# A change to a kernel

A Trainium2 kernel in raw Bass. Each change is traced through the code before it is run; then its result is given, and at the end why.

## The inputs

The reference program's inputs, by name, type and shape:

~~~text
x: float32 [4, 256, 128]
ctx_1024: float32 [4, 256, 128]
mask_BxSxS2_ik0: int32 [4, 256, 256]
L0_xattn_w_q: float32 [128, 128]
L0_xattn_w_k: float32 [128, 128]
L0_xattn_w_v: float32 [128, 128]
L0_xattn_w_o: float32 [128, 128]
L0_xattn_b_o: float32 [128]
L0_ffn_gate_w: float32 [32, 128]
L0_ffn_gate_bias: float32 [32]
L0_ffn_expert_gate: float32 [32, 64, 128]
L0_ffn_expert_up: float32 [32, 64, 128]
L0_ffn_expert_down: float32 [32, 128, 64]
L0_ffn_shared_gate: float32 [128, 128]
L0_ffn_shared_up: float32 [128, 128]
L0_ffn_shared_down: float32 [128, 128]
~~~

## The kernel

This version passes the check below. Parts that the changes do not touch are left out, as marked.

~~~python
from contextlib import ExitStack
import numpy as np
import concourse.bass as bass
from concourse import mybir
F32 = mybir.dt.float32
F32R = mybir.dt.float32r
BF16 = mybir.dt.bfloat16
I32 = mybir.dt.int32
ALU = mybir.AluOpType
ACT = mybir.ActivationFunctionType
AX = mybir.AxisListType
P = 128
B, S, D = 4, 256, 128
H, DK = 16, 8
T = B * S
NC = T // P
QC = S // P
PAIRS = H // 2
PARTS = 3
BLOCKS = 6
STACK = BLOCKS * DK
STACKM = STACK + PARTS
HALFP = P // 2
VW = 32
VSLOT = VW // 2
E, I = 32, 64
NG, GE = 4, 8
TOPK = 8
FF = E * I + 2 * I
NI = FF // P
HALF = T // 2
HC = HALF // P
MASKED = -float(2**30)
QSCALE = float(1.0 / np.sqrt(np.float32(DK)))
EPS = 1e-5
ROUTED_SCALING = 2.5
# ... lines 37 to 49 stand in the diff
        def sb_twice(first, then):
            with ExitStack() as early:
                before = [early.enter_context(nc.sbuf_tensor(*t)) for t in first]
            return before, [sb(*t) for t in then]
        def psum(name, shape, dt=F32):
            return ctx.enter_context(nc.psum_tensor(name, shape, dt))
        def sem(name):
            return ctx.enter_context(nc.semaphore(name))
        x_sb = sb("x_sb", [P, NC, D], F32)
# ... lines 59 to 61 left out
        id_sb = sb("id_sb", [P, P], F32)
        idb_sb = sb("idb_sb", [P, P], BF16)
        m_sb = sb("m_sb", [P, 2, B, QC, S], I32)
        mq_sb, mt_sb = m_sb[:, 0], m_sb[:, 1]
        biasq = sb("biasq", [P, B, QC, S], BF16)
        biast = sb("biast", [P, B, QC, S], BF16)
        top_bias = sb("top_bias", [P, NC], F32)
        any_key = sb("any_key", [P, NC], F32)
        stats = sb("stats", [P, NC, 6], F32)
        mean_var = sb("mean_var", [P, NC, 2], F32)
        vareps = sb("vareps", [P, NC], F32)
        rstd = sb("rstd", [P, NC], F32)
        rs = sb("rs", [P, NC], F32)
        minus_half = sb("minus_half", [P, NC], F32)
        xn = sb("xn", [P, NC, D], F32)
        xnT = sb("xnT", [P, T], F32)
        stack = sb("stack", [P, PAIRS, 2, T], BF16)
        vs = sb("vs", [P, NC, H, VW], F32)
        def vs_of(u):
            return vs[:, :, :, :].rearrange("p c (g u j) w -> p (c g) u j w", u=2, j=4)[:, :, u]
        top = sb("top", [P, B, QC, H], F32)
        top_rest = sb("top_rest", [P, QC, H], F32)
        ntop = sb("ntop", [P, QC, PARTS, H], BF16)
        ntopT = sb("ntopT", [PARTS * H, 2, S], BF16)
        (prob,), (gate, gu, hid, hidh, hidl) = sb_twice(
# ... lines 87 to 98 stand in the diff
        onT = sb("onT", [P, S], F32)
        stats2 = sb("stats2", [P, NC, 6], F32)
        mean_var2 = sb("mean_var2", [P, NC, 2], F32)
        vareps2 = sb("vareps2", [P, NC], F32)
        rstd2 = sb("rstd2", [P, NC], F32)
        xn2 = xn
        x1 = xnT[:, :].rearrange("p (c d) -> p c d", d=D)
        xh = sb("xh", [P, T], F32R)
        xl = sb("xl", [P, T], F32R)
        gw_sb = sb("gw_sb", [P, E], F32)
        gwh = sb("gwh", [P, E], F32R)
        gwl = sb("gwl", [P, E], F32R)
        gb_sb = sb("gb_sb", [P, E], F32)
        w_sb = sb("w_sb", [P, FF], F32)
        wgh = sb("wgh", [P, FF], F32R)
        wgl = sb("wgl", [P, FF], F32R)
        wuh = sb("wuh", [P, FF], F32R)
# ... lines 116 to 122 stand in the diff
        gscore = sb("gscore", [P, HC, 10], F32)
        gbest = sb("gbest", [P, HC, 8], F32)
        gtake = sb("gtake", [P, HC, 8], F32)
        gleft = sb("gleft", [P, HC, 10], F32)
        gmask = sb("gmask", [P, HC, NG], F32)
        cmask = sb("cmask", [P, HC, E], F32)
        ebest = sb("ebest", [P, HC, 8], F32)
        eleft = sb("eleft", [P, HC, E], F32)
# ... lines 131 to 139 stand in the diff
        o_ps = psum("o_ps", [P, 512])
        m_ps = psum("m_ps", [P, 512])
        m_psb = m_ps[:, :].bitcast(BF16)
        d_xrest, d_ctxrest = sem("loaded_x_rest"), sem("loaded_ctx_rest")
        d_x, d_wq, d_wk, d_wv, d_wo = (sem(f"loaded_{n}") for n in ("x", "wq", "wk", "wv", "wo"))
# ... lines 145 to 151 stand in the diff
        m_out = [sem(f"maxima_in_dram{b}") for b in range(B)]
        m_in = [sem(f"maxima_loaded{b}") for b in range(B)]
        pool_set = sem("pool_set")
        bo_added = sem("bo_added")
        biasq_ready = sem("biasq_ready")
        biast_ready = sem("biast_ready")
# ... lines 158 to 174 left out
        p_ready = sem("p_ready")
        pv_done = sem("pv_done")
        oT_ready = sem("oT_ready")
        m_written = sem("m_written")
        m_read = sem("m_read")
# ... lines 180 to 183 left out
        rstd2_ready = sem("rstd2_ready")
        xn2_ready = sem("xn2_ready")
        xh_ready, xl_ready = sem("xh_ready"), sem("xl_ready")
        w_rounded = sem("w_rounded")
# ... lines 188 to 196 stand in the diff
        wd_split = sem("wd_split")
        down_done = sem("down_done")
        yT_ready = sem("yT_ready")
        stored = sem("stored")
        uses = [("xnT", 0), ("xnT", 1), ("ntop", 0), ("xnT", 2), ("xnT", 3)]
        for b in range(B):
            if b == B - 1:
                uses += [("eneg", 0)]
            if b >= 1:
                uses += [("o", b - 1, 1), ("on", b - 1), ("proj", b - 1)]
# ... lines 207 to 220 stand in the diff
            return t_ps[:, 0, 0:KSPANS[i][1]]
        def q_place(b):
            return t_ps[:, 0 if b == B - 1 else 1, 0:S]
        block = ctx.enter_context(nc.Block())
        @block.sync
        def _(sp):
            xv = x.rearrange("(c p) d -> p c d", p=P)
            sp.dma_start(x_sb[:, 0:QC, :], xv[:, 0:QC, :]).then_inc(d_x, 16)
            sp.dma_start(mq_sb[:, 0, :, :], maskq[0].rearrange("(c p) k -> p c k", p=P)).then_inc(d_mq[0], 16)
            sp.dma_start(wk_sb[:, :], wkT).then_inc(d_wk, 16)
            sp.dma_start(ctxT_sb[:, 0:S], ctxT[:, 0:S]).then_inc(d_ctx, 16)
            sp.dma_start(id_sb[:, :], ident).then_inc(d_id, 16)
            sp.dma_start(wq_sb[:, :], wqT).then_inc(d_wq, 16)
            sp.dma_start(x_sb[:, QC:NC, :], xv[:, QC:NC, :]).then_inc(d_xrest, 16)
            def to_dram(which, parts, span, part, count, block, times, out):
                t0, n = span
                src = parts[:, part:part + count, t0:t0 + n]
                if times > 1:
                    src = src.broadcast_to([P, times, n])
                sp.dma_start(qk_dram[block:block + count * times, :, which, t0:t0 + n].rearrange("c r t -> r c t"),
                             src).then_inc(out, 16)
            def k_to_dram(i):
                sp.wait_ge(k_low, i + 1)
                for block, count in ((0, 3), (3, 2), (5, 1)):
                    to_dram(1, kp, KSPANS[i], 0, count, block, 1, k_out[i])
            def q_to_dram(i):
                sp.wait_ge(q_high, 2 * i + 1)
                to_dram(0, qp, QSPANS[i], 0, 1, 0, 3, q_out[i])
                sp.wait_ge(q_high, 2 * i + 2)
                to_dram(0, qp, QSPANS[i], 1, 1, 3, 2, q_out[i])
                sp.wait_ge(q_low, i + 1)
                to_dram(0, qp, QSPANS[i], 2, 1, 5, 1, q_out[i])
            def stacks_back(b):
                t0, n = QSPANS[b]
                sp.wait_ge(k_out[span_of(b)], 48)
                sp.wait_ge(q_out[b], 48)
                src = qk_dram.rearrange("c (d j p) w t -> j (c d) (p w) t", d=DK, j=2)
                for j in range(2):
                    sp.dma_start(stack[HALFP * j:HALFP * j + STACK, :, :, t0:t0 + n].rearrange("r p w t -> r (p w) t"),
                                 src[j, :, :, t0:t0 + n]).then_inc(stack_in[b], 16)
            sp.dma_start(wv_sb[:, :], wvT).then_inc(d_wv, 16)
            sp.dma_start(idb_sb[:, :], identb).then_inc(d_idb, 16)
            k_to_dram(0)
            sp.dma_start(ctxT_sb[:, S:T], ctxT[:, S:T]).then_inc(d_ctxrest, 16)
            sp.dma_start(mq_sb[:, 1, :, :], maskq[1].rearrange("(c p) k -> p c k", p=P)).then_inc(d_mq[1], 16)
# ... lines 266 to 270 left out
            for b in range(B):
                sp.wait_ge(ntopT_ready, b + 1)
                sp.dma_start(m_dram[b], ntopT[:, b % 2, :]).then_inc(m_out[b], 16)
                sp.wait_ge(m_out[b], 16)
                src = m_dram[b].rearrange("(c p j) t -> j c p t", c=PARTS, j=2)
                for j in range(2):
                    sp.dma_start(stack[HALFP * j + STACK:HALFP * j + STACKM, :, 0, b * S:(b + 1) * S],
                                 src[j]).then_inc(m_in[b], 16)
                if b == 0:
                    k_to_dram(2)
# ... lines 281 to 289 stand in the diff
            nc.gpsimd.memset(minus_half[:, :], -0.5).then_inc(pool_set, 1)
            pool.wait_ge(pool_set, 1)
            for n, (a, e) in enumerate(((0, QC), (QC, NC))):
                pool.wait_ge(var_ready, n + 1)
# ... lines 294 to 302 left out
            pool.wait_ge(biasq_ready, 2)
            for b in range(2, B):
                pool.wait_ge(d_mq[b], 16)
                nc.gpsimd.tensor_scalar(biasq[:, b, :, :], mq_sb[:, b, :, :], 0.0, MASKED,
                                        ALU.is_equal, ALU.mult).then_inc(biasq_ready, 1)
            pool.dma_start(w_sb[:, :], wgT).then_inc(d_wg, 16)
            for b in range(B):
                pool.wait_ge(d_mt[b], 16)
                nc.gpsimd.tensor_scalar(biast[:, b, :, :], mt_sb[:, b, :, :], 0.0, MASKED,
                                        ALU.is_equal, ALU.mult).then_inc(biast_ready, 1)
            pool.dma_start(bo_sb[:, :], bo.partition_broadcast(P)).then_inc(d_bo, 16)
            pool.dma_start(wo_sb[:, :], woT).then_inc(d_wo, 16)
            pool.dma_start(gw_sb[:, :], gwT).then_inc(d_gw, 16)
            pool.dma_start(gb_sb[:, :], gbias.partition_broadcast(P)).then_inc(d_gb, 16)
            pool.wait_ge(d_bo, 16)
            pool.wait_ge(xn_ready, NC)
            for c in range(NC):
                last = nc.gpsimd.tensor_tensor(xb_sb[:, c, :], x_sb[:, c, :], bo_sb[:, :], ALU.add)
            last.then_inc(bo_added, 1)
            pool.wait_ge(d_gw, 16)
            nc.gpsimd.tensor_copy(gwh[:, :], gw_sb[:, :]).then_inc(gw_split, 1)
            pool.wait_ge(gw_split, 1)
            nc.gpsimd.tensor_tensor(gwl[:, :], gw_sb[:, :], gwh[:, :].bitcast(F32), ALU.subtract).then_inc(gw_split, 1)
            def rstd2_step(b):
                pool.wait_ge(var2_ready, b + 1)
                cs = slice(QC * b, QC * b + QC)
                nc.gpsimd.tensor_tensor(rstd2[:, cs], vareps2[:, cs], minus_half[:, cs], ALU.pow).then_inc(rstd2_ready, 1)
            for r, (hi, lo) in enumerate(((wgh, wgl), (wuh, wul))):
                pool.wait_ge(w_rounded, PIECES * (r + 1))
                nc.gpsimd.tensor_tensor(lo[:, :], w_sb[:, :], hi[:, :].bitcast(F32), ALU.subtract).then_inc(w_split, 1)
                if r == 0:
                    pool.wait_ge(m_in[1], 32)
                    pool.wait_ge(w_split, 1)
                    pool.dma_start(w_sb[:, :], wuT).then_inc(d_wu, 16)
# ... lines 337 to 343 stand in the diff
            nc.gpsimd.tensor_tensor(wdl[:, :, :], wd_sb[:, :, :], wdh[:, :, :].bitcast(F32),
                                    ALU.subtract).then_inc(wd_split, 1)
            rstd2_step(2)
            for k in range(2 * NI):
# ... lines 348 to 350 left out
                nc.gpsimd.tensor_tensor(hidl[:, k % PART_RING, :], hid[:, k % 3, :],
                                        hidh[:, k % PART_RING, :].bitcast(F32), ALU.subtract).then_inc(hidl_ready, 1)
        @block.tensor
        def _(pe):
            def m_use(*key):
                n = use(*key)
                if n:
                    pe.wait_ge(m_read, n)
            def k_proj(i):
# ... lines 360 to 363 left out
                nc.tensor.matmul(k_place(i), wk_sb[:, :], ctxT_sb[:, t0:t0 + n],
                                 start=True, stop=True).then_inc(k_ps, 1)
            def x_transposes(i):
# ... lines 367 to 369 left out
                for c in range(n // P):
                    last = nc.tensor.transpose(m_ps[:, c * P:(c + 1) * P], xn[:, t0 // P + c, :], id_sb[:, :])
                last.then_inc(m_written, 1)
# ... lines 373 to 385 left out
            def v_proj(i):
                pe.wait_ge(v_ready if i else d_wv, 2 * i if i else 16)
                for c in range(4):
                    last = nc.tensor.matmul(o_ps[:, c * P:(c + 1) * P],
                                            ctxT_sb[:, (4 * i + c) * P:(4 * i + c + 1) * P], wv_sb[:, :],
                                            start=True, stop=True)
                last.then_inc(v_ps, 1)
            def scores(n):
# ... lines 394 to 398 left out
                if p == 0:
                    pe.wait_ge(biasq_ready, b + 1)
# ... lines 401 to 404 left out
                for c in range(QC):
                    for j in range(2):
                        rows = slice(HALFP * j, HALFP * j + STACK)
                        last = nc.tensor.matmul(s_ps[:, r + j, c * S:(c + 1) * S],
# ... lines 409 to 411 left out
                last.then_inc(s_ready, 1)
            def scores_t(n):
                b, p = pair_col[n]
                t0 = b * S
                if n == 0:
                    pe.wait_ge(k_rest, len(KSPANS))
                    pe.wait_ge(q_rest, B)
                    pe.wait_ge(d_ones, 32)
                if p == 0:
                    pe.wait_ge(biast_ready, b + 1)
                    pe.wait_ge(m_in[b], 32)
                def mask(j):
                    if n >= 1:
                        pe.wait_ge(p_ready, 2 * n - 1 + j)
# ... lines 426 to 445 left out
            def pv(q):
                b, g, u = q // 4, q // 2 % 2, q % 2
                pe.wait_ge(p_ready, 4 * q + 4)
# ... lines 449 to 453 left out
                for c in range(QC):
                    for j in range(4):
                        n = 2 * q + j // 2
                        last = nc.tensor.matmul(o_ps[VW * j:VW * (j + 1), g * S:(g + 1) * S],
# ... lines 458 to 460 left out
                                                skip_group_check=True)
                last.then_inc(pv_done, 1)
            def ntop_transpose(b):
                m_use("ntop", b)
                pe.wait_ge(ntop_ready, b + 1)
                for c in range(QC):
                    last = nc.tensor.transpose(m_psb[0:PARTS * H, c * P:(c + 1) * P], ntop[:, c, :, :], idb_sb[:, :])
                last.then_inc(m_written, 1)
            def o_transpose(b, half):
                m_use("o", b, half)
                pe.wait_ge(oT_ready, 2 * b + half + 1)
                for c in range(QC):
                    last = nc.tensor.transpose(m_ps[:, c * P:(c + 1) * P], oT[:, half, c * P:(c + 1) * P], id_sb[:, :])
                last.then_inc(m_written, 1)
            def on_transpose(b):
                m_use("on", b)
                pe.wait_ge(o_ready, 2 * b + 2)
                for c in range(QC):
                    last = nc.tensor.transpose(m_ps[:, c * P:(c + 1) * P], o_sb[:, QC * b + c, :], id_sb[:, :])
                last.then_inc(m_written, 1)
            def out_proj(b):
# ... lines 482 to 485 left out
                for c in range(QC):
                    last = nc.tensor.matmul(m_ps[:, c * P:(c + 1) * P], onT[:, c * P:(c + 1) * P], wo_sb[:, :],
                                            start=True, stop=True)
                last.then_inc(m_written, 1)
            def xn2_transpose(b):
                m_use("xn2T", b)
                pe.wait_ge(xn2_ready, b + 1)
                for c in range(QC):
                    last = nc.tensor.transpose(m_ps[:, c * P:(c + 1) * P], xn2[:, QC * b + c, :], id_sb[:, :])
                last.then_inc(m_written, 1)
            def logits(b):
                m_use("logit", b)
# ... lines 498 to 500 left out
                t = slice(b * S, (b + 1) * S)
                out = m_ps[0:E, 0:S]
# ... lines 503 to 505 left out
            def eneg_transpose(f):
                m_use("eneg", f)
                pe.wait_ge(eneg_ready, 2 * f + 2)
                for c in range(HC):
                    last = nc.tensor.transpose(m_ps[:, c * E:(c + 1) * E],
                                               eneg[0:E, (HC * f + c) * P:(HC * f + c + 1) * P], id_sb[0:E, 0:E])
# ... lines 512 to 521 stand in the diff
            def residual(f):
                if f == 0:
                    pe.wait_ge(oT_ready, 2 * B)
                else:
                    m_use("wT", 1)
                    pe.wait_ge(m_read, use("wT", 1) + 1)
                pe.wait_ge(x1_ready, 2 * f + 2)
                for c in range(HC):
# ... lines 530 to 539 stand in the diff
                    pe.wait_ge(w_split, 2)
                for r, (hi, lo, ready, free) in enumerate(((wgh, wgl, g_ready, gate_ready),
                                                           (wuh, wul, u_ready, gu_ready))):
                    if k >= 2:
                        pe.wait_ge(free, k - 1)
                    out = s_ps[:, 2 * r + k % 2, :]
# ... lines 546 to 574 stand in the diff
            k_proj(0)
            pe.wait_ge(d_id, 16)
            x_transposes(0)
            pe.wait_ge(d_wq, 16)
# ... lines 579 to 597 left out
            for n in range(NP):
                b, p = pair_col[n]
                if n >= 1 and n + AHEAD < NP:
# ... lines 601 to 611 left out
                    on_transpose(b - 1)
                if b >= 1 and p == 3:
                    out_proj(b - 1)
                if p == 4 and b + 1 < B:
# ... lines 616 to 631 stand in the diff
                     6: lambda: xn2_transpose(B - 1), 7: lambda: logits(B - 1), 8: lambda: eneg_transpose(1),
                     NI - 1: lambda: w_transpose(1), NI: lambda: residual(1)}
# ... lines 634 to 640 stand in the diff
        @block.scalar
        def _(act):
            def high_part(i, ps, place, span, parts, high, scale):
                t0, n = span
                act.wait_ge(ps, i + 1)
                nc.scalar.activation(parts[:, 0, t0:t0 + n], place, ACT.Copy, scale=scale).then_inc(high, 1)
            def mid_part(i, span, parts, high, rest_ready, rest):
                t0, n = span
                act.wait_ge(rest_ready, i + 1)
                nc.scalar.activation(parts[:, 1, t0:t0 + n], rest[:, 0:n], ACT.Copy).then_inc(high, 1)
            def v_copy(i):
                act.wait_ge(v_ps, i + 1)
                for u in range(2):
                    src = o_ps[:, :].rearrange("p (c u j d) -> p c u j d", u=2, j=4, d=DK)[:, :, u]
                    nc.scalar.activation(vs_of(u)[:, 8 * i:8 * i + 8, :, u * VSLOT:u * VSLOT + DK], src,
                                         ACT.Copy).then_inc(v_ready, 1)
            def xnT_copy(i):
                t0, n = QSPANS[i]
                act.wait_ge(m_written, use("xnT", i) + 1)
                nc.scalar.activation(xnT[:, t0:t0 + n], m_ps[:, 0:n], ACT.Copy).then_inc(m_read, 1)
                act.wait_ge(m_read, use("xnT", i) + 1)
                act.sem_inc(xnT_ready, 1)
            def ntopT_copy(b):
# ... lines 664 to 666 left out
                nc.scalar.activation(ntopT[:, b % 2, :], m_psb[0:PARTS * H, 0:S], ACT.Copy).then_inc(m_read, 1)
                act.wait_ge(m_read, use("ntop", b) + 1)
                act.sem_inc(ntopT_ready, 1)
            def exp(n):
                if n >= 4:
                    act.wait_ge(pv_done, (n - 4) // 2 + 1)
                for j in range(2):
                    act.wait_ge(t_ready, 2 * n + j + 1)
                    nc.scalar.activation(prob[:, n % 4, j, :, :].rearrange("p c q -> p (c q)"), t_ps[:, j, :],
                                         ACT.Exp).then_inc(p_ready, 1)
            def oT_copy(h):
                act.wait_ge(pv_done, 2 * h + 2)
                if h >= 2:
                    act.wait_ge(m_written, use("o", h // 2 - 1, h % 2) + 1)
                nc.scalar.activation(oT[:, h % 2, :], o_ps[:, h % 2 * S:(h % 2 + 1) * S], ACT.Copy).then_inc(oT_ready, 1)
            def onT_copy(b):
                act.wait_ge(m_written, use("on", b) + 1)
                nc.scalar.activation(onT[:, :], m_ps[:, 0:S], ACT.Copy).then_inc(m_read, 1)
                act.wait_ge(m_read, use("on", b) + 1)
                act.sem_inc(onT_ready, 1)
            def xh_copy(b):
                act.wait_ge(m_written, use("xn2T", b) + 1)
                nc.scalar.activation(xh[:, b * S:(b + 1) * S], m_ps[:, 0:S], ACT.Copy).then_inc(xh_ready, 1)
            def eneg_step(b):
                act.wait_ge(m_written, use("logit", b) + 1)
# ... lines 692 to 702 stand in the diff
                c = slice(i * FF // PIECES, (i + 1) * FF // PIECES)
                nc.scalar.activation((wgh, wuh)[r][:, c], w_sb[:, c], ACT.Copy).then_inc(w_rounded, 1)
            def silu(k):
                act.wait_ge(g_ready, k + 1)
# ... lines 707 to 709 left out
            def hidden_high(k):
                act.wait_ge(hid_ready, k + 1)
                if k >= PART_RING:
                    act.wait_ge(down_done, k - PART_RING + 1)
                nc.scalar.activation(hidh[:, k % PART_RING, :], hid[:, k % 3, :], ACT.Copy).then_inc(hidh_ready, 1)
            def wd_high(i):
                if i == 0:
# ... lines 717 to 719 left out
                    act.wait_ge(d_wd, 16)
                c = slice(i * FF // PIECES, (i + 1) * FF // PIECES)
                nc.scalar.activation(wdh[:, :, :].rearrange("p c d -> p (c d)")[:, c],
                                     wd_sb[:, :, :].rearrange("p c d -> p (c d)")[:, c], ACT.Copy).then_inc(wd_split, 1)
            def y_copy(f):
                act.wait_ge(down_done, (f + 1) * NI)
                bank = o_ps if f == 0 else m_ps
                nc.scalar.activation(yT[:, f * HALF:(f + 1) * HALF], bank[:, :], ACT.Copy).then_inc(yT_ready, 1)
            def k_high_part(i):
                high_part(i, k_ps, k_place(i), KSPANS[i], kp, k_high, 1.0)
            def k_mid_part(i):
                mid_part(i, KSPANS[i], kp, k_high, k_rest, rest_k)
# ... lines 732 to 748 left out
            for j in range(2):
                act.dma_start(stack[HALFP * j + STACK:HALFP * j + STACKM, :, 1, :],
                              ones.rearrange("c (p t) -> c p t", p=PAIRS)).then_inc(d_ones, 16)
# ... lines 752 to 760 left out
            for n in range(NP):
# ... lines 762 to 768 left out
                    w_high(1, n - 12)
                if 16 <= n < 16 + PIECES:
                    wd_high(n - 16)
                if b >= 1 and p == 2:
# ... lines 773 to 787 stand in the diff
                    silu(k)
                hidden_high(k - 1)
                if k in steps:
                    steps[k]()
            y_copy(1)
        @block.vector
        def _(dve):
            chain = [0]
            def link(ins):
                chain[0] += 1
                ins.then_inc(dve_step, 1)
                dve.wait_ge(dve_step, chain[0])
            def bias_q(b):
                dve.wait_ge(d_mq[b], 16)
                link(nc.vector.tensor_scalar(biasq[:, b, :, :], mq_sb[:, b, :, :], 0.0, MASKED,
                                             ALU.is_equal, ALU.mult))
                dve.sem_inc(biasq_ready, 1)
            def keys_left(b):
                if b >= 2:
                    dve.wait_ge(biasq_ready, b + 1)
                cs = slice(QC * b, QC * b + QC)
                link(nc.vector.tensor_reduce(top_bias[:, cs], biasq[:, b, :, :], AX.X, ALU.max))
                link(nc.vector.tensor_scalar(any_key[:, cs], top_bias[:, cs], MASKED, None, ALU.is_gt))
            def moments(a, e, src, st, mv, ve, ready):
                for c in range(a, e):
                    last = nc.vector.bn_stats(st[:, c, :], src[:, c, :])
                link(last)
                for c in range(a, e):
                    last = nc.vector.bn_aggr(mv[:, c, :], st[:, c, :])
                link(last)
                nc.vector.tensor_scalar(ve[:, a:e], mv[:, a:e, 1], EPS, None, ALU.add).then_inc(ready, 1)
            def normalise(i):
# ... lines 820 to 822 left out
                for c in range(a, e):
                    nc.vector.tensor_scalar(xn[:, c, :], x_sb[:, c, :], mean_var[:, c, 0:1], rs[:, c:c + 1],
                                            ALU.subtract, ALU.mult).then_inc(xn_ready, 1)
            def rest_step(i, place, span, parts, high, rest_ready, rest, scale):
                t0, n = span
                dve.wait_ge(high, 2 * i + 1)
                nc.vector.scalar_tensor_tensor(out=rest[:, 0:n], in0=place, scalar=scale,
                                               in1=parts[:, 0, t0:t0 + n], op0=ALU.mult,
                                               op1=ALU.subtract).then_inc(rest_ready, 1)
            def low_step(i, span, parts, high, rest_ready, rest, low):
# ... lines 833 to 835 left out
                nc.vector.tensor_tensor(parts[:, 2, t0:t0 + n], rest[:, 0:n], parts[:, 1, t0:t0 + n],
                                        ALU.subtract).then_inc(low, 1)
# ... lines 838 to 844 left out
            def minus_top(b):
# ... lines 846 to 852 left out
                nc.vector.tensor_tensor(ntop[:, :, 2, :], top_rest[:, :, :], ntop[:, :, 1, :],
                                        ALU.subtract).then_inc(ntop_ready, 1)
            def divide(b, half):
# ... lines 856 to 860 left out
                link(nc.vector.tensor_tensor(dst.rearrange("q c (h d) -> q c h d", d=DK), src[:, :, :, 0:DK],
                                             zinv[:, :, :].unsqueeze(3).broadcast_to([P, QC, H // 2, DK]), ALU.mult))
                dve.sem_inc(m_read, 1)
                dve.sem_inc(o_ready, 1)
            def x1_add(b):
                dve.wait_ge(m_written, use("proj", b) + 1)
                if b == 0:
                    dve.wait_ge(bo_added, 1)
                cs = slice(QC * b, QC * b + QC)
                link(nc.vector.tensor_tensor(x1[:, cs, :], m_ps[:, 0:S].rearrange("p (c d) -> p c d", c=QC),
                                             xb_sb[:, cs, :], ALU.add))
                dve.sem_inc(m_read, 1)
                dve.sem_inc(x1_ready, 1)
            def x1_moments(b):
                moments(QC * b, QC * b + QC, x1, stats2, mean_var2, vareps2, var2_ready)
            def normalise2(b):
                dve.wait_ge(rstd2_ready, b + 1)
                for c in range(QC * b, QC * b + QC):
                    last = nc.vector.tensor_scalar(xn2[:, c, :], x1[:, c, :], mean_var2[:, c, 0:1],
                                                   rstd2[:, c:c + 1], ALU.subtract, ALU.mult)
                last.then_inc(xn2_ready, 1)
            def xl_step(b):
                dve.wait_ge(xh_ready, b + 1)
                t = slice(b * S, (b + 1) * S)
                link(nc.vector.tensor_tensor(xl[:, t], m_ps[:, 0:S], xh[:, t].bitcast(F32), ALU.subtract))
                dve.sem_inc(m_read, 1)
                dve.sem_inc(xl_ready, 1)
# ... lines 888 to 894 stand in the diff
                        dve.wait_ge(d_gb, 16)
                        dve.wait_ge(pool_set, 2)
                    link(nc.vector.tensor_scalar(wfin[:, cs, :], m_ps[:, 0:HC * E].rearrange("p (c e) -> p c e", c=HC),
                                                 1.0, None, ALU.add))
                    dve.sem_inc(m_read, 1)
                    link(nc.vector.reciprocal(score[:, cs, :], wfin[:, cs, :]))
                    link(nc.vector.tensor_tensor(choice[:, cs, :], score[:, cs, :],
                                                 gb_sb[:, :].unsqueeze(1).broadcast_to([P, HC, E]), ALU.add))
                def best_of_groups():
                    for c in chunks:
                        for g in range(NG):
                            last = nc.vector.max(gtop[:, c, g, :], choice[:, c, g * GE:(g + 1) * GE])
                    link(last)
                def group_scores():
                    link(nc.vector.tensor_tensor(gscore[:, cs, 0:NG], gtop[:, cs, :, 0], gtop[:, cs, :, 1], ALU.add))
                    for c in chunks:
                        last = nc.vector.max(gbest[:, c, :], gscore[:, c, :])
                    link(last)
                    link(nc.vector.tensor_copy(gtake[:, cs, 0:2], gbest[:, cs, 0:2]))
                def chosen_groups():
                    for c in chunks:
                        last = nc.vector.match_replace(gleft[:, c, :], gtake[:, c, :], gscore[:, c, :], TAKEN)
                    link(last)
                    link(nc.vector.tensor_scalar(gmask[:, cs, :], gleft[:, cs, 0:NG], TAKEN, None, ALU.is_equal))
                    link(nc.vector.tensor_tensor(cmask[:, cs, :].rearrange("p c (g e) -> p c g e", e=GE),
                                                 choice[:, cs, :].rearrange("p c (g e) -> p c g e", e=GE),
                                                 gmask[:, cs, :].unsqueeze(3).broadcast_to([P, HC, NG, GE]), ALU.mult))
                def chosen_experts():
                    for c in chunks:
                        last = nc.vector.max(ebest[:, c, :], cmask[:, c, :])
                    link(last)
                    for c in chunks:
                        last = nc.vector.match_replace(eleft[:, c, :], ebest[:, c, :], cmask[:, c, :], TAKEN)
                    link(last)
                def chosen_scores():
# ... lines 930 to 964 stand in the diff
                low_step(i, KSPANS[i], kp, k_high, k_rest, rest_k, k_low)
            def q_rest_step(i):
                rest_step(i, q_place(i), QSPANS[i], qp, q_high, q_rest, rest_q[:, i % 2, :], QSCALE)
            def q_low_step(i):
                low_step(i, QSPANS[i], qp, q_high, q_rest, rest_q[:, i % 2, :], q_low)
# ... lines 970 to 977 left out
            moments(QC, NC, x_sb, stats, mean_var, vareps, var_ready)
# ... lines 979 to 997 left out
            keys_left(3)
            normalise(3)
            row_max(PAIRS + 1)
            q_rest_step(3)
# ... lines 1002 to 1008 stand in the diff
                    row_max(n + AHEAD)
                    if (n + AHEAD) % PAIRS == PAIRS - 1:
                        minus_top((n + AHEAD) // PAIRS)
                if b >= 1 and p == 1:
# ... lines 1013 to 1022 left out
                if b == B - 1:
                    for i in first_routing.get(p, ()):
                        routing(0)[i]()
            steps = {2: lambda: divide(B - 1, 1), 4: lambda: x1_add(B - 1), 5: lambda: x1_moments(B - 1),
                     6: lambda: normalise2(B - 1), 7: lambda: xl_step(B - 1)}
            steps.update({NI - 8 + n: step for n, step in enumerate(routing(1))})
            for k in range(2 * NI):
# ... lines 1030 to 1032 left out
_OUT = "outT"
def kernel(**inputs):
    import ml_dtypes
    import concourse.bacc as bacc
    from concourse.bass_utils import run_bass_kernel_spmd
    a = {k: np.asarray(v) for k, v in inputs.items()}
    bf = ml_dtypes.bfloat16
    def in_turn(w):
# ... lines 1041 to 1050 stand in the diff
        "wqT": by_feature(a["L0_xattn_w_q"]),
        "wkT": by_feature(a["L0_xattn_w_k"]),
        "wvT": in_turn(a["L0_xattn_w_v"]).T,
        "woT": a["L0_xattn_w_o"].T,
# ... lines 1055 to 1057 left out
        "gwT": a["L0_ffn_gate_w"].T,
        "gbias": a["L0_ffn_gate_bias"],
        "wgT": np.concatenate([a["L0_ffn_expert_gate"].reshape(E * I, D), a["L0_ffn_shared_gate"]]).T,
        "wuT": np.concatenate([a["L0_ffn_expert_up"].reshape(E * I, D), a["L0_ffn_shared_up"]]).T,
        "wdT": np.concatenate([a["L0_ffn_expert_down"].transpose(0, 2, 1).reshape(E * I, D),
# ... lines 1063 to 1069 stand in the diff
    nc = bacc.Bacc("TRN2", target_bir_lowering=False, num_devices=1)
# ... lines 1071 to 1077 stand in the diff
    return r.results[0][_OUT].T.reshape(B, S, D)
~~~

## The check

Each version is built for the chip and then run in the instruction-level simulator with its race detector on. The run must end, and the outputs must be finite and agree with the reference within bounds. A version can fail by a data race, a semaphore race, a deadlock, NaN or inf, wrong values, a read of memory that it has not written, or a refusal by the build. The simulator fills memory that was never written with NaN and refuses most reads of bytes that still belong to an earlier tile.

## Change 1, to the kernel above

~~~diff
--- before.py
+++ after.py
@@ -37,13 +37,14 @@
 FILL = -3.0e38
 TAKEN = 3.0e38
 PART_RING = 4
+WB_RING = 3
 LAG = 2
 PIECES = 4
 AHEAD = 12
 KSPANS = [(0, S), (S, S), (2 * S, 2 * S)]
 QSPANS = [(b * S, S) for b in range(B)]
 def build(nc, x, ctxT, wqT, wkT, wvT, woT, bo, maskq, maskT, gwT, gbias, wgT, wuT, wdT,
-          ident, identb, sel, ones, qk_dram, m_dram, outT):
+          ident, identb, ones, qk_dram, m_dram, w_dram, outT):
     with ExitStack() as ctx:
         def sb(name, shape, dt):
             return ctx.enter_context(nc.sbuf_tensor(name, shape, dt))
@@ -87,12 +88,12 @@
             [("prob", [P, 4, 2, QC, S], F32)],
             [("gate", [P, 3, HALF], F32), ("gu", [P, 2, HALF], F32), ("hid", [P, 3, HALF], F32),
              ("hidh", [P, PART_RING, HALF], F32R), ("hidl", [P, PART_RING, HALF], F32R)])
-        (ctxT_sb, qp, kp, rest_q, rest_k, wq_sb, wk_sb, wv_sb), (wdh, wdl, eneg, wparts) = sb_twice(
+        (ctxT_sb, qp, kp, rest_q, rest_k, wq_sb, wk_sb, wv_sb), (wdh, wdl, eneg, wfin) = sb_twice(
             [("ctxT_sb", [P, T], F32), ("qp", [P, PARTS, T], BF16), ("kp", [P, PARTS, T], BF16),
              ("rest_q", [P, 2, S], F32), ("rest_k", [P, HALF], F32),
              ("wq_sb", [P, P], F32), ("wk_sb", [P, P], F32), ("wv_sb", [P, P], F32)],
             [("wdh", [P, NI, D], F32R), ("wdl", [P, NI, D], F32R), ("eneg", [P, T], F32),
-             ("wparts", [P, NC, PARTS, E], BF16)])
+             ("wfin", [P, HC, E], F32)])
         oT = sb("oT", [P, 2, S], F32)
         zinv = sb("zinv", [P, QC, H // 2], F32)
         o_sb = sb("o_sb", [P, NC, D], F32)
@@ -116,7 +117,7 @@
         wul = sb("wul", [P, FF], F32R)
         m_flat = m_sb[:, :, :, :, :].rearrange("p a b c k -> p (a b c k)")
         wd_sb = m_flat[:, 0:FF].bitcast(F32).rearrange("p (c d) -> p c d", d=D)
-        sel_sb = m_flat[0:PARTS * E, FF:FF + (NI - 1) * P // 2].bitcast(BF16)
+        wb_sb = m_flat[:, FF:FF + WB_RING * HALF].bitcast(F32).rearrange("p (n t) -> p n t", n=WB_RING)
         score = sb("score", [P, HC, E], F32)
         choice = sb("choice", [P, HC, E], F32)
         gtop = sb("gtop", [P, HC, NG, 8], F32)
@@ -131,9 +132,7 @@
         wsel = sb("wsel", [P, HC, E], F32)
         wsum = sb("wsum", [P, HC], F32)
         winv = sb("winv", [P, HC], F32)
-        wfin = sb("wfin", [P, HC, E], F32)
-        wrest = sb("wrest", [P, HC, E], F32)
-        wT = sb("wT", [PARTS * E, T], BF16)
+        w_rows = eneg
         yT = x_sb[:, :, :].rearrange("p c d -> p (c d)")
         s_ps = psum("s_ps", [P, 4, 512])
         t_ps = psum("t_ps", [P, 2, 512])
@@ -145,7 +144,7 @@
         d_ctx, d_id, d_idb, d_bo = (sem(f"loaded_{n}") for n in ("ctx", "ident", "identb", "bo"))
         d_mq = [sem(f"loaded_maskq{b}") for b in range(B)]
         d_mt = [sem(f"loaded_maskT{b}") for b in range(B)]
-        d_gw, d_gb, d_wg, d_wu, d_wd, d_sel, d_ones = (sem(f"loaded_{n}") for n in ("gw", "gb", "wg", "wu", "wd", "sel", "ones"))
+        d_gw, d_gb, d_wg, d_wu, d_wd, d_ones = (sem(f"loaded_{n}") for n in ("gw", "gb", "wg", "wu", "wd", "ones"))
         q_out = [sem(f"q_parts_in_dram{b}") for b in range(B)]
         k_out = [sem(f"k_parts_in_dram{i}") for i in range(len(KSPANS))]
         stack_in = [sem(f"stacks_loaded{b}") for b in range(B)]
@@ -188,9 +187,11 @@
         w_split = sem("w_split")
         gw_split = sem("gw_split")
         eneg_ready = sem("eneg_ready")
-        wparts_ready = sem("wparts_ready")
-        wT_ready = sem("wT_ready")
-        g_ready, u_ready, wb_ready = sem("g_ready"), sem("u_ready"), sem("wb_ready")
+        wfin_ready = sem("wfin_ready")
+        w_rows_ready = sem("w_rows_ready")
+        w_out = [sem(f"routing_in_dram{f}") for f in range(2)]
+        wb_in = [sem(f"routing_loaded{n}") for n in range(WB_RING)]
+        g_ready, u_ready = sem("g_ready"), sem("u_ready")
         gate_ready = sem("gate_ready")
         gu_ready = sem("gu_ready")
         hid_ready, hidh_ready, hidl_ready = sem("hid_ready"), sem("hidh_ready"), sem("hidl_ready")
@@ -207,14 +208,21 @@
             if b + 1 < B:
                 uses += [("ntop", b + 1)]
             uses += [("o", b, 0)]
+            if b == B - 1:
+                uses += [("wT", 0)]
             if b >= 1:
                 uses += [("xn2T", b - 1), ("logit", b - 1)]
-        uses += [("wT", 0), ("o", B - 1, 1), ("on", B - 1), ("proj", B - 1), ("xn2T", B - 1), ("logit", B - 1),
+        uses += [("o", B - 1, 1), ("on", B - 1), ("proj", B - 1), ("xn2T", B - 1), ("logit", B - 1),
                  ("eneg", 1), ("wT", 1)]
         def use(*key):
             return uses.index(tuple(key))
         pair_col = [(b, p) for b in range(B) for p in range(PAIRS)]
         NP = len(pair_col)
+        def chunk_of(k):
+            f, i = divmod(k, NI)
+            c = (i - f) % NI
+            return f, c, (f * (NI - 1) + c if c < NI - 1 else None)
+        step_of = {chunk_of(k)[2]: k for k in range(2 * NI)}
         def span_of(b):
             return min(b, len(KSPANS) - 1)
         def k_place(i):
@@ -281,9 +289,25 @@
                     for late in range(2, B):
                         q_to_dram(late)
                         stacks_back(late)
-            for f in range(2):
+            def store(f):
                 sp.wait_ge(yT_ready, f + 1)
                 sp.dma_start(outT[:, f * HALF:(f + 1) * HALF], yT[:, f * HALF:(f + 1) * HALF]).then_inc(stored, 16)
+            sp.wait_ge(biasq_ready, B)
+            sp.wait_ge(biast_ready, B)
+            for f in range(2):
+                sp.wait_ge(w_rows_ready, f + 1)
+                sp.dma_start(w_dram[f], w_rows[0:E, f * HALF:(f + 1) * HALF]).then_inc(w_out[f], 16)
+                sp.wait_ge(w_out[f], 16)
+                for c in range(NI - 1):
+                    n = f * (NI - 1) + c
+                    if n >= WB_RING:
+                        sp.wait_ge(hid_ready, step_of[n - WB_RING] + 1)
+                    if (f, c) == (1, 6):
+                        store(0)
+                    sp.dma_start(wb_sb[:, n % WB_RING, :],
+                                 w_dram[f, 2 * c:2 * c + 2, :].unsqueeze(1).broadcast_to([2, I, HALF])
+                                 ).then_inc(wb_in[n % WB_RING], 16)
+            store(1)
             sp.wait_ge(stored, 32)
         @block.gpsimd
         def _(pool):
@@ -337,7 +361,6 @@
                     pool.wait_ge(biasq_ready, B)
                     pool.wait_ge(biast_ready, B)
                     pool.dma_start(wd_sb[:, :, :], wdT.rearrange("(c p) d -> p c d", p=P)).then_inc(d_wd, 16)
-                    pool.dma_start(sel_sb, sel).then_inc(d_sel, 16)
                     rstd2_step(0)
             rstd2_step(1)
             pool.wait_ge(wd_split, PIECES)
@@ -512,10 +535,9 @@
                 last.then_inc(m_written, 1)
             def w_transpose(f):
                 m_use("wT", f)
-                pe.wait_ge(wparts_ready, f + 1)
+                pe.wait_ge(wfin_ready, f + 1)
                 for c in range(HC):
-                    last = nc.tensor.transpose(m_psb[0:PARTS * E, c * P:(c + 1) * P],
-                                               wparts[:, HC * f + c, :, :], idb_sb[:, :])
+                    last = nc.tensor.transpose(m_ps[0:E, c * P:(c + 1) * P], wfin[:, c, :], id_sb[:, :])
                 last.then_inc(m_written, 1)
             def y_bank(f):
                 return o_ps if f == 0 else m_ps
@@ -530,10 +552,10 @@
                     nc.tensor.matmul(y_bank(f)[:, c * P:(c + 1) * P], x1[:, HC * f + c, :], id_sb[:, :],
                                      start=(c == 0), stop=False, skip_group_check=True)
             def gate_up(k):
-                f, i = divmod(k, NI)
+                f, c, _ = chunk_of(k)
                 t = slice(f * HALF, (f + 1) * HALF)
-                w = slice(i * P, (i + 1) * P)
-                if i == 0:
+                w = slice(c * P, (c + 1) * P)
+                if k % NI == 0:
                     pe.wait_ge(xl_ready, 2 * f + 2)
                 if k == 0:
                     pe.wait_ge(top_ready, NP)
@@ -546,29 +568,16 @@
                     nc.tensor.matmul(out, hi[:, w], xh[:, t], start=True, stop=False)
                     nc.tensor.matmul(out, hi[:, w], xl[:, t], start=False, stop=False)
                     nc.tensor.matmul(out, lo[:, w], xh[:, t], start=False, stop=True).then_inc(ready, 1)
-            def spread(k):
-                f, i = divmod(k, NI)
-                if i == NI - 1:
-                    return
-                if k == 0:
-                    pe.wait_ge(p_ready, 2 * NP)
-                    pe.wait_ge(d_sel, 16)
-                if i == 0:
-                    pe.wait_ge(wT_ready, f + 1)
-                if k >= 2:
-                    pe.wait_ge(hid_ready, k - 1)
-                nc.tensor.matmul(t_ps[:, k % 2, :], sel_sb[:, i * P:(i + 1) * P], wT[:, f * HALF:(f + 1) * HALF],
-                                 start=True, stop=True).then_inc(wb_ready, 1)
             def down(k):
-                f, i = divmod(k, NI)
+                f, c, _ = chunk_of(k)
                 pe.wait_ge(hidh_ready, k + 1)
                 if k == 0:
                     pe.wait_ge(wd_split, PIECES + 1)
                 out, h, l = y_bank(f)[:, :], hidh[:, k % PART_RING, :], hidl[:, k % PART_RING, :]
-                nc.tensor.matmul(out, wdh[:, i, :], h, start=False, stop=False, skip_group_check=True)
-                nc.tensor.matmul(out, wdl[:, i, :], h, start=False, stop=False, skip_group_check=True)
+                nc.tensor.matmul(out, wdh[:, c, :], h, start=False, stop=False, skip_group_check=True)
+                nc.tensor.matmul(out, wdl[:, c, :], h, start=False, stop=False, skip_group_check=True)
                 pe.wait_ge(hidl_ready, k + 1)
-                nc.tensor.matmul(out, wdh[:, i, :], l, start=False, stop=(i == NI - 1),
+                nc.tensor.matmul(out, wdh[:, c, :], l, start=False, stop=(k % NI == NI - 1),
                                  skip_group_check=True).then_inc(down_done, 1)
             pe.wait_ge(d_wk, 16)
             pe.wait_ge(d_ctx, 16)
@@ -616,16 +625,15 @@
                     ntop_transpose(b + 1)
                 if p == 5:
                     o_transpose(b, 0)
+                if (b, p) == (B - 1, 6):
+                    w_transpose(0)
                 if b >= 1 and p == 6:
                     xn2_transpose(b - 1)
                 if b >= 1 and p == 7:
                     logits(b - 1)
             gate_up(0)
             pv(NP // 2 - 1)
-            w_transpose(0)
             gate_up(1)
-            spread(0)
-            spread(1)
             residual(0)
             o_transpose(B - 1, 1)
             steps = {2: lambda: on_transpose(B - 1), 3: lambda: out_proj(B - 1),
@@ -634,7 +642,6 @@
             for k in range(2, 2 * NI + LAG):
                 if k < 2 * NI:
                     gate_up(k)
-                    spread(k)
                 down(k - LAG)
                 if k in steps:
                     steps[k]()
@@ -692,11 +699,11 @@
                 nc.scalar.activation(eneg[0:E, b * S:(b + 1) * S], m_ps[0:E, 0:S], ACT.Exp, scale=-1.0).then_inc(m_read, 1)
                 act.wait_ge(m_read, use("logit", b) + 1)
                 act.sem_inc(eneg_ready, 1)
-            def wT_copy(f):
+            def w_rows_copy(f):
                 act.wait_ge(m_written, use("wT", f) + 1)
-                nc.scalar.activation(wT[:, f * HALF:(f + 1) * HALF], m_psb[0:PARTS * E, 0:HALF], ACT.Copy).then_inc(m_read, 1)
+                nc.scalar.activation(w_rows[0:E, f * HALF:(f + 1) * HALF], m_ps[0:E, 0:HALF], ACT.Copy).then_inc(m_read, 1)
                 act.wait_ge(m_read, use("wT", f) + 1)
-                act.sem_inc(wT_ready, 1)
+                act.sem_inc(w_rows_ready, 1)
             def w_high(r, i):
                 if i == 0:
                     act.wait_ge((d_wg, d_wu)[r], 16)
@@ -773,15 +780,16 @@
                     onT_copy(b - 1)
                 if p == 4 and b + 1 < B:
                     ntopT_copy(b + 1)
+                if (b, p) == (B - 1, 6):
+                    w_rows_copy(0)
                 if b >= 1 and p == 6:
                     xh_copy(b - 1)
                 if b >= 1 and p == 7:
                     eneg_step(b - 1)
             silu(0)
             oT_copy(NP // 4 - 1)
-            wT_copy(0)
             steps = {2: lambda: onT_copy(B - 1), 6: lambda: xh_copy(B - 1), 7: lambda: eneg_step(B - 1),
-                     NI - 1: lambda: wT_copy(1)}
+                     NI - 1: lambda: w_rows_copy(1)}
             steps[NI + LAG] = lambda: y_copy(0)
             for k in range(1, 2 * NI + 1):
                 if k < 2 * NI:
@@ -888,7 +896,6 @@
             def routing(f):
                 cs = slice(0, HC)
                 chunks = range(HC)
-                parts = wparts[:, HC * f:HC * f + HC]
                 def scores_step():
                     dve.wait_ge(m_written, use("eneg", f) + 1)
                     if f == 0:
@@ -930,35 +937,29 @@
                     link(nc.vector.scalar_tensor_tensor(out=wsel[:, cs, :], in0=eleft[:, cs, :], scalar=TAKEN,
                                                         in1=score[:, cs, :], op0=ALU.is_equal, op1=ALU.mult))
                     link(nc.vector.tensor_reduce(wsum[:, cs], wsel[:, cs, :], AX.X, ALU.add))
+                def weights():
                     link(nc.vector.tensor_scalar(wsum[:, cs], wsum[:, cs], 1e-20, None, ALU.add))
                     link(nc.vector.reciprocal(winv[:, cs], wsum[:, cs]))
-                def weights():
-                    link(nc.vector.scalar_tensor_tensor(out=wfin[:, cs, :], in0=wsel[:, cs, :], scalar=ROUTED_SCALING,
-                                                        in1=winv[:, cs].unsqueeze(2).broadcast_to([P, HC, E]),
-                                                        op0=ALU.mult, op1=ALU.mult))
-                    link(nc.vector.tensor_copy(parts[:, :, 0, :], wfin[:, cs, :]))
-                    link(nc.vector.tensor_tensor(wrest[:, cs, :], wfin[:, cs, :], parts[:, :, 0, :], ALU.subtract))
-                def weight_parts():
-                    link(nc.vector.tensor_copy(parts[:, :, 1, :], wrest[:, cs, :]))
-                    nc.vector.tensor_tensor(parts[:, :, 2, :], wrest[:, cs, :], parts[:, :, 1, :],
-                                            ALU.subtract).then_inc(wparts_ready, 1)
+                    nc.vector.scalar_tensor_tensor(out=wfin[:, cs, :], in0=wsel[:, cs, :], scalar=ROUTED_SCALING,
+                                                   in1=winv[:, cs].unsqueeze(2).broadcast_to([P, HC, E]),
+                                                   op0=ALU.mult, op1=ALU.mult).then_inc(wfin_ready, 1)
                 return [scores_step, best_of_groups, group_scores, chosen_groups, chosen_experts, chosen_scores,
-                        weights, weight_parts]
+                        weights]
             def hidden(k):
-                f, i = divmod(k, NI)
+                _, _, n = chunk_of(k)
                 dve.wait_ge(gate_ready, k + 1)
                 dve.wait_ge(u_ready, k + 1)
                 if k >= 3:
                     dve.wait_ge(hidl_ready, k - 2)
-                routed = i < NI - 1
+                routed = n is not None
                 dst = gu[:, k % 2, :] if routed else hid[:, k % 3, :]
                 nc.vector.tensor_tensor(dst, s_ps[:, 2 + k % 2, :], gate[:, k % 3, :], ALU.mult).then_inc(gu_ready, 1)
                 dve.wait_ge(gu_ready, k + 1)
                 if not routed:
                     dve.sem_inc(hid_ready, 1)
                     return
-                dve.wait_ge(wb_ready, f * (NI - 1) + i + 1)
-                nc.vector.tensor_tensor(hid[:, k % 3, :], t_ps[:, k % 2, :], gu[:, k % 2, :], ALU.mult).then_inc(hid_ready, 1)
+                dve.wait_ge(wb_in[n % WB_RING], 16 * (n // WB_RING + 1))
+                nc.vector.tensor_tensor(hid[:, k % 3, :], wb_sb[:, n % WB_RING, :], gu[:, k % 2, :], ALU.mult).then_inc(hid_ready, 1)
             def k_rest_step(i):
                 rest_step(i, k_place(i), KSPANS[i], kp, k_high, k_rest, rest_k, 1.0)
             def k_low_step(i):
@@ -1002,7 +1003,7 @@
             row_max(PAIRS + 2)
             q_low_step(3)
             row_max(PAIRS + 3)
-            first_routing = {0: (0, 1), 1: (2, 3), 2: (4, 5), 4: (6,), 6: (7,)}
+            first_routing = {0: (0, 1), 1: (2, 3), 2: (4,), 4: (5, 6)}
             for n in range(NP):
                 b, p = pair_col[n]
                 if n + AHEAD < NP:
@@ -1041,10 +1042,6 @@
         return w.reshape(2, 4, 2, DK, D).transpose(0, 2, 1, 3, 4).reshape(D, D)
     def by_feature(w):
         return in_turn(w).reshape(PAIRS, 2, DK, D).transpose(3, 2, 1, 0).reshape(D, D)
-    select = np.zeros((PARTS, E, NI - 1, 2, I), bf)
-    for i in range(NI - 1):
-        for j in range(2):
-            select[:, 2 * i + j, i, j, :] = 1
     arrays = {
         "x": a["x"].reshape(T, D),
         "ctxT": a["ctx_1024"].reshape(T, D).T,
@@ -1063,7 +1060,6 @@
                                a["L0_ffn_shared_down"].T]),
         "ident": np.eye(P, dtype=np.float32),
         "identb": np.eye(P).astype(bf),
-        "sel": select.reshape(PARTS * E, (NI - 1) * P),
         "ones": np.ones((PARTS, PAIRS * T), bf),
     }
     arrays = {f"in_{k}": np.ascontiguousarray(v) for k, v in arrays.items()}
@@ -1071,7 +1067,8 @@
     args = [nc.dram_tensor(k, v.shape, mybir.dt.from_np(v.dtype), kind="ExternalInput").ap()
             for k, v in arrays.items()]
     scratch = [nc.dram_tensor("qk_blocks", [BLOCKS, P, 2, T], BF16, kind="Internal").ap(),
-               nc.dram_tensor("maxima", [B, PARTS * H, S], BF16, kind="Internal").ap()]
+               nc.dram_tensor("maxima", [B, PARTS * H, S], BF16, kind="Internal").ap(),
+               nc.dram_tensor("routing", [2, E, HALF], F32, kind="Internal").ap()]
     out = nc.dram_tensor(_OUT, [D, T], F32, kind="ExternalOutput").ap()
     build(nc, *args, *scratch, out)
     r = run_bass_kernel_spmd(nc, [arrays], core_ids=[0])
~~~

### Trace

1. Hunks, in order.
   - `WB_RING = 3` is new. `sel` leaves the arguments and `w_dram` joins them.
   - `wparts` leaves the second set of `sb_twice` and `wfin` [P,4,32] F32 enters it.
   - `sel_sb` becomes `wb_sb`, three 512-column F32 slots in `m_sb`.
   - `wrest` and `wT` go, and `w_rows = eneg`.
   - Semaphores `d_sel`, `wparts_ready`, `wT_ready`, `wb_ready` go. `wfin_ready`, `w_rows_ready`, `w_out[2]`, `wb_in[3]` come.
   - `("wT", 0)` moves in `uses`. `chunk_of` and `step_of` are added.
   - SP stores routing rows to DRAM and loads 32 broadcasts. The Pool loses the `sel` load.
   - PE: `w_transpose` is in F32, `gate_up` and `down` take chunk `c`, and `spread` with its `t_ps` writes is removed. `w_transpose(0)` moves to (3,6).
   - ACT: `w_rows_copy` replaces `wT_copy`.
   - DVE: routing has seven steps, and `hidden` reads `wb_sb` behind `wb_in`.
   - The host drops `select` and adds the `routing` scratch.

2. Space. The first set is 4096+6144+6144+2048+2048+512+512+512 = 22016 bytes. The second is 8704+8704+4096+512 = 22016 bytes. `wfin` sits at 21504..22016, exactly over `wv_sb`. The first `wfin` write, in `scores_step`, waits `m_written` for `("eneg", 0)`, which PE raises at b = 3, while the reader `v_proj` belongs to the early V projection. Its call is not printed. TensorE matmuls complete in program order, so with that call early the overlay is ordered.

3. `wb_sb` spans words 2176..3712 of 4096, so it fits and misses `wd_sb`. Do mask readers still use those bytes? SP waits `biasq_ready` at B and `biast_ready` at B before the first load, and those count all the conversions.

4. The `m_ps` sequence. For b = 3 `uses` reads eneg 0, o(2,1), on 2, proj 2, o(3,0), wT 0, xn2T 2, logit 2. PE issues `o_transpose(b, 0)` at p = 5, then at p = 6 `w_transpose(0)` and `xn2_transpose(2)`, then logits at 7. ACT has `w_rows_copy(0)` before `xh_copy(2)`. The orders agree. The position of `eneg_transpose(0)` is left out.

5. The transpose. `wfin[:, c, :]` [128,32] F32 with `id_sb` gives [32,128] at `m_ps[0:E, c*P:...]`. Four fill 512 columns of one bank. The ACT copy to `w_rows[0:E, 0:512]` overwrites eneg half 0, whose reader `eneg_transpose(0)` precedes on PE. `eneg_step(2)` writes 512:768, which is disjoint. For f = 1, `scores_step` rewrites `wfin` only after `m_written` of eneg 1, which PE raises after wT 0.

6. Chunk indices. For k = 0, n = 0. For k = 16, c = 16 and n is None. For k = 17, c = (0-1)%17 = 16 and n is None. For k = 18, c = 0 and n = 16. For k = 33, c = 15 and n = 31. `step_of[n]` is n below 16 and n+2 above. The `stop` flag moved to `k % NI == NI - 1`, the true last step of each half.

7. Ring. n = 3 waits `hid_ready` 1 and goes to slot 0, with `wb_in[0]` reaching 32, and `hidden(3)` waits 16*(1+1) = 32. n = 16 waits `step_of[13]+1` = 14. n = 31 waits `step_of[28]+1` = 31. The previous load on a slot's semaphore was already waited by the `hidden` that frees it, so no two loads share one in flight.

8. Could the second half deadlock? `w_rows_ready` 2 comes from ACT at k = 16, after PE's `w_transpose(1)` at k = 16 and DVE routing step 15. None needs n = 16, first wanted at k = 18. `store(0)` stands before n = 22. It needs `y_copy(0)` at ACT k = 19 and `down(16)` at PE k = 18, while n = 21 is already issued. No cycle appears.

9. The broadcast DMA has destination [128,512] and source [2,64,512]. The element counts match, and the SBUF side steps partitions in dim 0 only. Whether the builder accepts differing ranks is not shown, and the Trainium skill does not say.

10. The removed block carried waits: `p_ready` 2*NP and, on DVE, `wb_ready`. `t_ps` loses its late use, so the first guarded nothing else on PE. What did `wb_ready` 1 order? `spread(0)` stood after `pv(NP // 2 - 1)` on PE, so it told DVE that pv(15) was over. Does DVE still need that?

11. The overlay: `prob` is 16384 bytes, four slots of 4096. Over it lie `gate` at 0..6144, `gu` at 6144..10240 and `hid` at 10240..16384. `hid[:, 0, :]` is 10240..12288, the j = 1 half of prob slot 2. pv(15) reads n = 30 and 31, slots 2 and 3. So `hidden(0)`'s second multiply writes bytes that pv(15) reads.

12. Waits before that write:
    - `gate_ready` 1 is from `silu(0)`, which needs `g_ready` 1 from `gate_up(0)`. ACT runs `silu(0)` before `oT_copy(NP // 4 - 1)`, whose `pv_done` 16 wait therefore comes too late.
    - `u_ready` 1 is also `gate_up(0)`, issued before pv(15).
    - `gu_ready` 1 is DVE's own.
    - `wb_in[0]` 16 goes back through `w_out[0]` and `w_rows_ready` 1 to `w_transpose(0)` at (3,6), before pv(15).
    - `biasq_ready` and `biast_ready` say nothing of pv.

    Nothing printed reaches pv(15). Lines 707-709 of `silu` and the three lines of DVE's last loop are left out. An unseen `pv_done` wait there would close this, but none is printed.

13. Neighbours. The first `gu` write, slot 0 at 6144..8192, lies on prob slot 1, last read by pv(14), with `gate_up(0)` behind it. `hidden(1)` writes gu slot 1 after `gate_ready` 2, and `silu(1)` follows `oT_copy(7)` with `pv_done` 16, so it is ordered. `hidh` starts at 16384, outside prob. Only `hidden(0)` is exposed.

14. Weighing. Ring counts, `m_ps` turns, chunk order and space hold. The DMA shape is a small doubt. The fault to expect is the unordered pair of DVE's write of `hid[:, 0, :]` and PE's read of `prob` slot 2 in pv(15), once ordered by `wb_ready`. The race detector should report it before any value is compared. The forecast is a data race.

Verdict before the run: it fails with a data race (chance of passing: 14 in 100).

### Result

The version failed with a data race.

~~~text
RaceCondition: Single-core race (core 0)
WRITE(hid) without proper synchronization with prior op READ(prob) which is PE instruction #608, but this WRITE is only synchronized with PE instructions through #606.
Prior Instruction I-1170 :  PE Matmult out=[dt.float32@o_ps_set+16640:[[512, 32], [1, 256]]] in=[dt.float32@prob_set+2560:[[4096, 128], [1, 256]], dt.float32@vs_set+3488:[[4096, 128], [1, 32]]] start_tensor_calc=False stop_tensor_calc=False tile_size=(128, 32) tile_position=(0, 32) 
Current Instruction I-2571 : DVE TensorTensor wait:S[routing_loaded0]>=16 out=[dt.float32@hid_set:[[1536, 128], [1, 512]]] in=[dt.float32@m_sb_set+2176:[[4096, 128], [1, 512]], dt.float32@gu_set:[[1024, 128], [1, 512]]] op=AluOpType.mult  update:S[hid_ready]++1
~~~

## Trying a fix

Steps 10 to 12 found it: DVE's `hid` write behind `routing_loaded0` and PE #608, pv(15)'s read of `prob`, which `wb_ready` ordered. DVE needs `pv_done` at `NP // 2` before that write; waiting in `hidden(0)` leaves PE and ACT order alone.

~~~diff
--- before.py
+++ after.py
@@ -959,4 +959,6 @@
                     dve.sem_inc(hid_ready, 1)
                     return
+                if k == 0:
+                    dve.wait_ge(pv_done, NP // 2)
                 dve.wait_ge(wb_in[n % WB_RING], 16 * (n // WB_RING + 1))
                 nc.vector.tensor_tensor(hid[:, k % 3, :], wb_sb[:, n % WB_RING, :], gu[:, k % 2, :], ALU.mult).then_inc(hid_ready, 1)
~~~

Each `pv` raises `pv_done` once on its last matmul, so 16 proves all sixteen finished before the first `hid` write; DVE order covers later ones. The old `wb_ready` wait already lay behind pv(15), so no new deadlock is expected. No space changes. The remaining risk is a later fault in the ring, the second half's routing or the broadcast values, which the race hid; the printed counts hold there, so a pass is likely. Chance of passing: 87 in 100.

The patched version passed the check.

The run confirms that the patched version passes the build, the simulator and the race detector; it was not run on a chip. The patch cures the fault: the wait covers all sixteen `pv` calls, and so every matmul of pv(15), those that do not read these bytes included, because `pv_done` rises only on its last matmul. It stands behind the first multiply, so that multiply is not held; the write of `hid` and the DVE work after it are. No other printed place needs mending.

## Why change 1 failed

The rule that decides the case is from the Trainium skill's architecture overview: engines run independently, and unsynchronized access to the same memory is a hazard. Before the change, `dve.wait_ge(wb_ready, ...)` protected the write, since `spread(0)` followed the last `pv` on PE and matmuls complete in program order. A chip could feed overwritten probabilities to the matmul; not run.

The trace in hindsight. The forecast was right, by the right cause. Steps 10 to 12 decided it and hold. Recounted: 22016 bytes for both sets, words 2176..3712, n = 31 waiting 31, and `oT_copy(7)` waiting for `pv_done` 16. Step 12 left open the left-out lines of `silu` and DVE's last loop; the message settles that no `pv_done` wait there covers the write. The patched version, which differs only by that wait, settles step 9's doubt about the broadcast DMA for the build and simulator, and the unseen `eneg_transpose(0)` and `v_proj` places in steps 2 and 4. Step 10's list omits the removed `hid_ready`, `wT_ready` and `d_sel` waits, which does not matter here.

To carry over. When a change removes a matmul and the semaphore its consumer waited on, list what earlier work of that engine the wait also ordered, and compare it with buffers overlaid on the consumer's output. A replacement wait fed from an earlier point of the program may not cover the last reader.
